# A change to a kernel

A Trainium2 kernel in raw Bass. Each change is traced through the code before it is run; then its result is given, and at the end why.

## The kernel

This version passes the check below. Parts that the changes do not touch are left out, as marked.

~~~python
from contextlib import ExitStack
import numpy as np
import concourse.bass as bass
from concourse import mybir
F32 = mybir.dt.float32
I32 = mybir.dt.int32
BF16 = mybir.dt.bfloat16
ALU = mybir.AluOpType
ACT = mybir.ActivationFunctionType
AX = mybir.AxisListType
P = 128
D = 128
G = 8
HALF = G // 2
SLOTS = 4
CHUNKS = 4
FIRST_CHUNK = 4
FAR = -1.0e38
# ... lines 19 to 24 stand in the diff
    return ap.to_broadcast(shape)
class Plan:
    def __init__(self, nc, ctx, x, src, edge_attr):
        self.N, self.E = x.shape[0], src.shape[0]
        tiles = -(-self.E // P)
        self.NG = -(-tiles // G)
        self.last_tiles = tiles - (self.NG - 1) * G
        self.TT = self.NG * G
        self.TB = -(-self.TT // P)
# ... lines 34 to 39 stand in the diff
            return ctx.enter_context(nc.sbuf_tensor(name, shape, dt))
        def dram(name, shape):
            return nc.dram_tensor(name, shape, F32, kind="Internal").ap()
        NB, TB, NP, TT = self.NB, self.TB, self.NP, self.TT
        self.banks = [ctx.enter_context(nc.psum_tensor(f"bank{b}", [P, 512], F32)) for b in range(8)]
        self.ident = sb("ident", [P, P])
        self.ident_b = sb("ident_b", [P, P], BF16)
        self.head8, self.head4 = sb("head8", [P, D]), sb("head4", [P, D])
# ... lines 48 to 61 left out
        self.whole_pen = sb("whole_pen", [P, TB * P])
        self.window_i = sb("window_i", [1, TB * P], I32)
        self.tile_last_i = sb("tile_last_i", [P, TB], I32)
# ... lines 65 to 70 stand in the diff
        self.row_tab = dram("row_tab", [2 * TB * P])
        self.gat_tab = dram("gat_tab", [NP, D + 16])
# ... lines 73 to 76 left out
        self.attr_tab = dram("attr_tab", [self.NG * P, G * P])
        self.part_tab = {H: dram(f"part_tab{H}", [TT * P, D + 2 * H]) for H in (8, 4)}
def wait(eng, sem, value):
    if isinstance(value, int) and value <= 0:
        return
    eng.wait_ge(sem, value)
def settle(eng, passed):
    eng.sem_inc(passed, 1)
class Stage:
# ... lines 86 to 90 left out
        self.left = shared["left"]
# ... lines 92 to 100 left out
    def indirect(self, name):
        return self.nc.alloc_semaphore(self.name(name))
# ... lines 103 to 110 left out
    def tensor(self, ctx, name, shape, dt=F32):
        return ctx.enter_context(self.nc.sbuf_tensor(self.name(name), shape, dt))
    def close(self):
        self.shared["left"] = list(self.used.values())
def chain(eng, sem):
    count = [0]
    def link(ins):
        count[0] += 1
        ins.then_inc(sem, 1)
        eng.wait_ge(sem, count[0])
    return link
def setup_graph(nc, pl, sems, x, src, dst, edge_weight, node_vec):
    sem = Stage(nc, sems)
    TB, NB = pl.TB, pl.NB
    E = pl.E
# ... lines 126 to 129 left out
    with ExitStack() as ctx:
        def sb(name, shape, dt=F32):
            return sem.tensor(ctx, name, shape, dt)
# ... lines 133 to 182 left out
        before = sb("before", [P, NB])
# ... lines 184 to 203 left out
        ps = pl.banks
        with nc.Block() as block:
# ... lines 206 to 253 left out
            def _(pool):
# ... lines 255 to 276 left out
                for half, (lo, hi) in enumerate(halves):
                    for b in range(lo, hi):
                        pool.indirect_dma_start(out=found[:, b, :], out_offset=None, in_=pl.dl_tab,
                                                in_offset=bass.IndirectOffsetOnAxis(ap=tb_i[:, b:b + 1], axis=0)
# ... lines 281 to 398 left out
            def _(pe):
                sem.clear_last(pe)
                def shift(bank, vals, n, done):
                    pe.matmul(ps[bank][:, 0:n], shift_m[:, :], vals[:, 0:n], start=True, stop=True)
                    pe.matmul(ps[bank][:, 64:64 + n - 1], corner_m[:, :], vals[:, 0:n - 1], start=True, stop=True
                              ).then_inc(done, 1)
                def prefix(bank, vals, n, done):
                    pe.matmul(ps[bank][:, 0:n], below_m[:, :], vals[:, 0:n], start=True, stop=True)
                    pe.matmul(ps[bank][:, 64:64 + n], ones_m[:, :], vals[:, 0:n], start=True, stop=True
                              ).then_inc(done, 1)
# ... lines 409 to 423 left out
                pe.transpose(ps[3][0:2 * TB, 0:P], tile_rows[:, :], pl.ident[:, :]).then_inc(rows_turned, 1)
                pe.wait_ge(dl_ready, 1)
                for n, tiles in enumerate((src_f, dl[:, :, P:2 * P], last_in_tile, weight)):
                    for half in range(2):
                        wait(pe, turned_used, 2 * n + half - 1)
# ... lines 429 to 438 left out
def edge_sweep(nc, pl, sems, kind, H, tab, q_tab, part_tab, last_rows, scale, w):
    sem = Stage(nc, sems)
    TW = tab.shape[1]
    QW = q_tab.shape[1]
    C = D // H
    R = G * H
    W = D + 2 * H
    NG = pl.NG
# ... lines 447 to 449 left out
    S = SLOTS
    act_builds = kind in ("tconv", "gatv2")
    with ExitStack() as ctx:
        def sb(name, shape, dt=F32):
            return sem.tensor(ctx, name, shape, dt)
# ... lines 455 to 474 left out
        if kind in ("gat", "tconv"):
            attr_t = [sb(f"attr_t{u}", [P, G * P]) for u in range(2 if kind == "gat" else S)]
# ... lines 477 to 483 left out
        small = pl.banks[5]
        alpha_t = small[0:R, 0:P]
# ... lines 486 to 492 stand in the diff
        neg_loaded = [sem(f"neg_loaded{u}") for u in range(S)]
        part_stored = [sem(f"part_stored{u}") for u in range(S)]
# ... lines 495 to 511 left out
        step = sem("score_step")
        STEPS = {"gat": 6, "gatv2": 4}.get(kind, 0)
        if kind in ("gat", "tconv"):
            attr_loaded = [sem(f"attr_loaded{u}") for u in range(S)]
# ... lines 516 to 525 left out
        ring = [(i, i // S, i % S) for i in range(NG + 3)]
        FIRST, LAST = 2 * S, (NG - 3) // S * S
        def bodies(eng, body):
            for i, k, u in ring[:NG + 3]:
                body(i, k, u, i)
        def near(i, k, u, n, d):
            return i + d, k + (u + d) // S, (u + d) % S, n + d
        def tiles_of(n):
# ... lines 534 to 539 stand in the diff
                window = [sp.alloc_register(sem.name(f"window{t}")) for t in range(G)]
                def load(i, k, u, n):
                    if n >= S:
                        wait(sp, q_done, (i - S + 1) * QB)
                    sp.load(window, pl.window_i[0:1, bass.ds(i * G, G)])
                    for t in range(G):
                        first = sp.snap(window[t], min_val=0, max_val=pl.NP)
                        sp.dma_start(qwin[u][:, t, :], q_tab[bass.ds(first, P), :]).then_inc(q_loaded[u], 16)
                    if n >= S:
                        wait(sp, max_done, i - S + 1)
                    marks = pl.neg_tab[bass.ds(i * G, G), :].unsqueeze(1)
                    sp.dma_start(neg[u][:, :], bc(marks, [G, H, 2 * P])).then_inc(neg_loaded[u], 16)
                    if kind == "tconv":
                        sp.dma_start(attr_t[u][:, :], pl.attr_tab[bass.ds(i * P, P), :]).then_inc(attr_loaded[u], 16)
                def load_messages(i, k, u, n):
                    if n >= S:
                        wait(sp, attr_turned, 2 * (i - S + 1))
# ... lines 557 to 567 left out
                    if pl.E > base + full * P:
                        sp.dma_start(attr[u][0:pl.E - base - full * P, full, 64:D],
                                     pl.edge_attr[base + full * P:pl.E, :]).then_inc(attr_loaded[u], 16)
                def store_parts(i, k, u, n):
                    wait(sp, part_copied, (i + 1) * NPAIR)
                    out = part_tab[bass.ds(i * (G * P), G * P), :].rearrange("(t p) w -> p t w", p=P)
                    sp.dma_start(out, part[u][:, :, :]).then_inc(part_stored[u], 16)
                def store_attr(i, k, u, n):
                    wait(sp, attr_copied, 2 * (i + 1))
                    sp.dma_start(pl.attr_tab[bass.ds(i * P, P), :], attr_t[u % 2][:, :]).then_inc(attr_stored[u % 2], 16)
                def body(*g):
# ... lines 579 to 582 left out
                        load_messages(*g)
                    if kind == "gat" and has(n, -3):
# ... lines 585 to 596 stand in the diff
            @block.gpsimd
            def _(pool):
                def gather(i, k, u, n):
                    if n >= S:
                        wait(pool, msg_done, 3 * (i - S + 1))
                    settle(pool, pool_passed)
                    for t in range(tiles_of(n)):
                        pool.indirect_dma_start(out=rows[u][:, t, :], out_offset=None, in_=tab,
                                                in_offset=bass.IndirectOffsetOnAxis(
                                                    ap=pl.src_col[:, i * G + t:i * G + t + 1], axis=0)
                                                ).then_inc(gathered[u], 16)
# ... lines 608 to 619 stand in the diff
                    wait(act, hot_turned, i + 1)
                    act.activation(hot_t[:, :, :], hot_ps[:, 0:G * P].rearrange("p (t e) -> p t e", t=G), ACT.Copy
                                   ).then_inc(hot_copied, 1)
                def cast_hot(i, k, u, n):
                    wait(act, hot_built, i + 1)
                    if n >= S:
                        wait(act, part_done, NPAIR * (i - S + 1))
                    act.activation(hot[u][:, :, :], hot_b[u % 2][:, :, :], ACT.Copy).then_inc(hot_cast, 1)
                def measure(i, k, u, n, half):
# ... lines 629 to 642 left out
                def exps(i, k, u, n):
# ... lines 644 to 646 left out
                    act.activation(prob[:, :], diff[:, :], ACT.Exp, scale=scale).then_inc(exp_done, 1)
                def copy_parts(i, k, u, n, c):
                    if n >= S and c == 0:
                        wait(act, part_stored[u], 16 * k)
# ... lines 651 to 657 left out
                def cosines(i, k, u, n):
                    wait(act, folded, i + 1)
                    if n >= S:
                        wait(act, attr_turned, 2 * (i - S + 1))
# ... lines 662 to 669 left out
                def body(*g):
# ... lines 671 to 692 left out
                    if kind == "gat" and u % 2 == 0:
                        for d in (-2, -1):
                            if has(n, d):
                                folds(*near(*g, d))
# ... lines 697 to 702 stand in the diff
                            measure(i, 0, i, i, half)
                        build_hot(i, 0, i, i)
# ... lines 705 to 708 left out
            def _(pe):
# ... lines 710 to 717 left out
                def spread(i, k, u, n, h):
# ... lines 719 to 731 left out
                                      attr_t[u][:, t * P:(t + 1) * P], w["We"][:, :], start=True, stop=True)
                    for t in range(h * per, (h + 1) * per):
# ... lines 734 to 742 stand in the diff
                    wait(pe, alpha_done, QB * (i + 1))
                    if n >= 1:
                        wait(pe, msg_done, 3 * i)
                    settle(pe, pe_passed)
                    pe.transpose(alpha_t, alpha[:, :, :].rearrange("p t h -> p (t h)"), pl.ident[:, :]
# ... lines 748 to 797 left out
            def _(v):
# ... lines 799 to 805 left out
                def maxima(i, k, u, n):
# ... lines 807 to 817 left out
                    v.tensor_tensor(diff[:, :], alpha_t, seg_max[:, :], ALU.subtract).then_inc(diff_done, 1)
                def stepper(i, done=0):
                    at = [done]
                    def then(ins):
                        at[0] += 1
                        ins.then_inc(step, 1)
                        wait(v, step, i * STEPS + at[0])
# ... lines 825 to 834 left out
                def scores(i, k, u, n, h):
# ... lines 836 to 843 left out
                    if kind == "tconv":
                        e = e_ps[h][:, :].rearrange("p (t d) -> p t d", t=HALF)
                        kv = rows[u][:, t0:t1, :].rearrange("p t (a d) -> p t a d", a=2)
                        v.tensor_tensor(kv, kv, bc(e.unsqueeze(2), [P, HALF, 2, D]), ALU.add).then_inc(e_used, 1)
# ... lines 848 to 860 left out
                def angles(i, k, u, n):
# ... lines 862 to 866 left out
                    then(v.tensor_tensor(rel[:, :], rows[u][:, :, D + H], pl.weight_col[:, bass.ds(i * G, G)], ALU.subtract))
                    then(v.tensor_tensor(ang[:, :, :], bc(rel[:, :].unsqueeze(2), [P, G, 64]),
                                         bc(Wt_ps.unsqueeze(1), [P, G, 64]), ALU.mult))
                    then(v.tensor_tensor(a3, ang[:, :, :], bc(bt_ps.unsqueeze(1), [P, G, 64]), ALU.add))
                    then(v.tensor_scalar(tn, a, float(1 / (2 * np.pi)), MAGIC, ALU.mult, ALU.add))
                    then(v.tensor_scalar(tn, tn, MAGIC, None, ALU.subtract))
                    then(v.scalar_tensor_tensor(a, tn, -TWO_PI_HIGH, a, ALU.mult, ALU.add))
                    if n >= S:
# ... lines 875 to 880 stand in the diff
                    if n >= 2:
                        wait(v, part_done, NPAIR * (i - 1))
                    vals = rows[u][:, :, TW - D:TW] if kind in ("tconv", "mha") else rows[u][:, :, 0:D]
                    p = prob_ps.rearrange("p (t h) -> p t h", h=H)
                    v.tensor_copy(out[:, :, D:D + H], p).then_inc(msg_done, 1)
# ... lines 886 to 891 stand in the diff
                def body(*g):
                    n = g[3]
                    if has(n, -1):
                        maxima(*near(*g, -1))
                    if kind == "gat":
                        if has(n):
                            angles(*g)
                        if n == NG - 1:
                            v.wait_ge(attr_turned, 2 * (NG - S))
                            v.memset(attr[(NG - 1) % S][:, :, 64:D], 0.0).then_inc(tail_zeroed, 1)
# ... lines 902 to 926 left out
                bodies(v, body)
        sem.close()
# ... lines 929 to 947 stand in the diff
        C = D // H
        head = pl.head8 if H == 8 else pl.head4
        part_tab = pl.part_tab[H]
# ... lines 951 to 957 left out
    with ExitStack() as ctx:
        def sb(name, shape, dt=F32):
            return sem.tensor(ctx, name, shape, dt)
        if merge:
            num, den, top = sb("num", [P, NT]), sb("den", [H, NT]), sb("top", [H, NT])
# ... lines 963 to 974 stand in the diff
            first_rows = part_tab.rearrange("(t r) w -> t (r w)", r=P)
            full_tiles = pl.TT // P * P
            own_got = [sem.lasting(f"own_gathered{c}")[0] for c in range(len(chunks))]
            turned_tiles, copied = sem("turned_tiles"), sem("copied")
            args_ready, exps_ready, spread = sem("args_ready"), sem("exps_ready"), sem("spread")
# ... lines 980 to 986 stand in the diff
            W1, b1, W2 = ffn
            PARTS = W1.shape[1] // P
# ... lines 989 to 993 left out
            hidden_ps, ffn_ps = ps[4:6], ps[6:8]
# ... lines 995 to 1035 left out
        def rows_ready(eng, c):
            if gat:
                eng.wait_ge(terms_ready, c + 1)
            else:
                eng.wait_ge(written, chunks[c][1] * len(groups))
        with nc.Block() as block:
            @block.sync
            def _(sp):
# ... lines 1044 to 1068 left out
                    sp.dma_start(t[:, :], a if len(a.shape) == 2 else a.partition_broadcast(P)).then_inc(pieces_loaded, 16)
                if merge:
                    def move_firsts(cols, done, load):
# ... lines 1072 to 1080 stand in the diff
                    move_firsts(W, firsts_loaded, True)
                    sp.wait_ge(firsts_joined, 1)
                    move_firsts(D + H, firsts_stored, False)
                    sp.wait_ge(firsts_stored, 16 * first_dmas)
                n_stored = 0
                for c, (lo, hi) in enumerate(chunks):
# ... lines 1087 to 1107 left out
            def _(pool):
                if merge:
                    gather_last(pool, pl, part_tab, last_rows, last_got, done_blocks, TB)
                    pool.wait_ge(firsts_stored, 16 * first_dmas)
                    for c, (lo, hi) in enumerate(chunks):
                        for b in range(lo, hi):
                            pool.indirect_dma_start(out=own[:, b, :], out_offset=None, in_=part_tab,
                                                    in_offset=bass.IndirectOffsetOnAxis(ap=pl.part_i[:, b:b + 1], axis=0)
                                                    ).then_inc(own_got[c], 16)
                if proj:
                    for c, (lo, hi) in enumerate(chunks):
                        if gat:
                            rows_ready(pool, c)
                        for b in range(lo, hi):
                            if not gat:
                                pool.wait_ge(written, (b + 1) * len(groups))
                            pool.indirect_dma_start(out=q_tab, out_offset=bass.IndirectOffsetOnAxis(
                                ap=pl.compact_i[:, b:b + 1], axis=0), in_=q_rows[:, b, :], in_offset=None
# ... lines 1126 to 1128 left out
            def _(pe):
                sem.clear_last(pe)
                if after == "norm":
                    pe.wait_ge(loaded, 16 * n_loads)
# ... lines 1133 to 1139 stand in the diff
                                ins = pe.transpose(ps[bank + half][0:n_rows, (g - a) * P:(g - a + 1) * P],
# ... lines 1141 to 1147 stand in the diff
                                      stop=True).then_inc(spread, 1)
                    pe.wait_ge(carried, 2)
                    for half, (a, b) in enumerate(HALVES):
                        for g in range(a, b):
# ... lines 1152 to 1158 stand in the diff
                    ins.then_inc(back, 1)
                if proj:
# ... lines 1161 to 1163 left out
                    def turn(b):
                        pe.wait_ge(block_ready, b + 1)
                        wait(pe, turned_copied, b - 1)
                        pe.transpose(in_ps[b % 2][:, 0:P], x_in[:, b, :], pl.ident[:, :]).then_inc(turned, 1)
# ... lines 1168 to 1177 left out
                def ffn_turn(b):
                    wait(pe, ffn_copied, b - 1)
                    pe.transpose(ps[b % 2][:, 0:P], pl.hn[:, b, :], pl.ident[:, :]).then_inc(ffn_turned, 1)
# ... lines 1181 to 1215 left out
            def _(act):
                def tiles():
                    n = 0
                    for to, n_rows, bank in ((num, P, 0), (den, H, 2), (top, H, 4)):
                        for half, (a, b) in enumerate(HALVES):
                            n += 1
                            act.wait_ge(turned_tiles, n)
                            act.activation(to[:, a * P:b * P], ps[bank + half][0:n_rows, 0:(b - a) * P], ACT.Copy
                                           ).then_inc(copied, 1)
                    act.wait_ge(args_ready, 1)
                    act.activation(keep_e[:, :], keep[:, :], ACT.Exp, scale=scale).then_inc(exps_ready, 1)
                    act.activation(take_e[:, :], take[:, :], ACT.Exp, scale=scale).then_inc(exps_ready, 1)
                    act.wait_ge(join_args, 1)
                    act.activation(f_own[:, :, :], d_own[:, :, :], ACT.Exp, scale=scale).then_inc(join_exps, 1)
                    act.activation(f_run[:, :, :], d_run[:, :, :], ACT.Exp, scale=scale).then_inc(join_exps, 1)
# ... lines 1231 to 1236 left out
                def elus(c):
                    lo, hi = chunks[c]
                    act.wait_ge(elu_args, c + 1)
                    act.activation(below[:, 0:hi - lo, :], below[:, 0:hi - lo, :], ACT.Exp).then_inc(elu_exps, 1)
                def ffn_copy(b):
                    act.wait_ge(ffn_turned, b + 1)
                    wait(act, hidden_done, b - 1)
                    act.activation(ffn_t[b % 2][:, :], ps[b % 2][:, 0:P], ACT.Copy).then_inc(ffn_copied, 1)
# ... lines 1245 to 1281 left out
                if after == "ffn":
                    for step in range(len(chunks) + 2):
# ... lines 1284 to 1289 left out
                        if step >= 2:
                            inputs(step - 2)
# ... lines 1292 to 1297 left out
            @block.vector
            def _(v):
# ... lines 1300 to 1327 stand in the diff
                    v.wait_ge(join_exps, 2)
# ... lines 1329 to 1335 stand in the diff
                                             bc(f_run[:, a:b, :].unsqueeze(3), [P, b - a, H, C]), ALU.mult))
                    link(v.tensor_tensor(first[:, :, D:D + H], s_own[:, :, :], s_run[:, :, :], ALU.add))
                    v.tensor_tensor(first[:, :, 0:D], first[:, :, 0:D], carry[:, :, :], ALU.add).then_inc(firsts_joined, 1)
                def join(c):
                    lo, hi = chunks[c]
                    n, s = hi - lo, slice(lo, hi)
                    v.wait_ge(own_got[c], 16 * n * (merges + 1))
# ... lines 1343 to 1428 left out
                if after == "norm":
                    v.wait_ge(cols_loaded, 32)
                    v.tensor_copy(beta_wide[:, :], bc(beta_col[:, :], [P, P])).then_inc(beta_ready, 1)
# ... lines 1432 to 1442 left out
                if after == "ffn":
                    v.wait_ge(vectors_loaded, 16 * len(vectors))
                    link(v.tensor_tensor(pl.x_sb[:, :, :], pl.x_sb[:, :, :], bc(rows[2][:, :].unsqueeze(1), [P, NB, D]), ALU.add))
                    for step in range(len(chunks) + 2):
                        if step < len(chunks):
                            join(step)
                            use(step).then_inc(ffn_ready, 1)
                        if 1 <= step <= len(chunks):
                            feed_forward(step - 1)
                            mean_and_spread(step - 1, pl.x_sb).then_inc(input_ready, 1)
# ... lines 1453 to 1470 left out
def gnn_kernel(nc, a, out):
    sems = {"sets": ([], []), "left": [], "lasting": {}, "stages": 0}
    with ExitStack() as ctx:
# ... lines 1474 to 1481 stand in the diff
        with ExitStack() as c:
            w = {k: tile(c, "gat_" + k, [P, 64]) for k in ("Wt", "bt")}
# ... lines 1484 to 1490 left out
        for n in "12":
            with ExitStack() as c:
                We = tile(c, "We" + n, [P, D])
                stage = dict(proj=conv(n), pieces=[(We, a["L1_gnn_We" + n])])
                if n == "1":
                    node_stage(nc, pl, sems, merge=parts, after="ffn", norm_input=True,
                               vectors=[a["L0_gnn_ln_gamma"], a["L0_gnn_ln_beta"], a["L0_gnn_b2"]],
                               ffn=(a["L0_gnn_W1"], a["L0_gnn_b1"], a["L0_gnn_W2"]), **stage)
                else:
                    node_stage(nc, pl, sems, merge=parts, after="hidden", **stage)
                parts = sweep("tconv", 4, pl.kv_tab, pl.q_tab, 32 ** -0.5, {"We": We})
        w = {k: a[f"L2_gnn_{k}"] for k in ("Wq", "bq", "Wk", "bk", "Wv", "bv", "Wr", "br")}
        node_stage(nc, pl, sems, merge=parts, after="stream", norm_input=True,
# ... lines 1504 to 1508 left out
        for n in "12":
            with ExitStack() as c:
# ... lines 1511 to 1513 left out
                if n == "1":
                    node_stage(nc, pl, sems, merge=parts, after="stream", norm_input=True, **stage)
                else:
                    node_stage(nc, pl, sems, merge=parts, after="norm", vectors=post("1"), **stage)
                parts = sweep("gatv2", 8, pl.xl_tab, pl.q_tab, 1.0, {"att": v})
        node_stage(nc, pl, sems, merge=parts, after="norm_stream", vectors=post("2"), out=out)
# ... lines 1520 to 1533 left out
~~~

## The check

Each version is built for the chip and then run in the instruction-level simulator with its race detector on. The run must end, and the outputs must be finite and agree with the reference within bounds. A version can fail by a data race, a semaphore race, a deadlock, NaN or inf, wrong values, a read of memory that it has not written, or a refusal by the build. The simulator fills memory that was never written with NaN and refuses most reads of bytes that still belong to an earlier tile.

## Change 1, to the kernel above

~~~diff
--- before.py
+++ after.py
@@ -19,6 +19,8 @@
 TINY = 1.0e-9
 EPS = 1.0e-5
 MAGIC = 12582912.0
+MERGE_LAG = 5
+MERGE_STEPS = 13
 TWO_PI_HIGH = 6.28125
 TWO_PI_LOW = float(2 * np.pi - 6.28125)
 def bc(ap, shape):
@@ -34,6 +36,10 @@
         self.NB = -(-self.N // P)
         self.NP = self.NB * P
         self.DL_W = 2 * P + 4
+        self.EARLY = 0
+        while (self.EARLY + 1) * (P // G) + MERGE_LAG + MERGE_STEPS <= self.NG + 3:
+            self.EARLY += 1
+        self.LATE = self.TB - self.EARLY
         self.edge_attr = edge_attr
         assert self.NG >= 16 and x.shape[1] == D
         def sb(name, shape, dt=F32):
@@ -65,6 +71,9 @@
         self.part_i = sb("part_i", [P, NB], I32)
         self.goes_on_pen = sb("goes_on_pen", [P, TB])
         self.has_edges = sb("has_edges", [P, NB])
+        self.num_run = sb("num_run", [P, 1 + P])
+        self.den_run = sb("den_run", [G, 1 + P])
+        self.top_run = sb("top_run", [G, 1 + P])
         self.compact_i = sb("compact_i", [P, NB], I32)
         self.dl_tab = dram("dl_tab", [TB * P, self.DL_W])
         self.neg_tab = dram("neg_tab", [TB * P, 2 * P])
@@ -486,7 +495,23 @@
         fwd = small[0:R, 3 * P:4 * P]
         prob_ps, max_ps = small[:, P:P + R], small[:, P + R:P + 2 * R]
         part_ps = [pl.banks[6], pl.banks[7]]
+        last = sb("last", [P, W])
+        first = sb("first", [P, W])
+        carry = sb("carry", [P, D])
+        num = sb("num", [P, P])
+        den = sb("den", [H, P])
+        keep, take = sb("keep", [H, P]), sb("take", [H, P])
+        den_in = sb("den_in", [P, H])
+        m_run, m_all = sb("m_run", [P, H]), sb("m_all", [P, H])
+        f_own, f_run = sb("f_own", [P, H]), sb("f_run", [P, H])
+        head = pl.head8 if H == 8 else pl.head4
+        turn_ps2 = small[:, 2 * P:3 * P]
         gathered = [sem.indirect(f"gathered{u}") for u in range(S)]
+        block_got = sem.indirect("block_got")
+        firsts_loaded, firsts_stored, firsts_joined = sem("firsts_loaded"), sem("firsts_stored"), sem("firsts_joined")
+        keep_args, keep_exps = sem("keep_args"), sem("keep_exps")
+        join_args, join_exps = sem("join_args"), sem("join_exps")
+        runs_ready, merge_step = sem("runs_ready"), sem("merge_step")
         last_got, passes = sem.lasting("last_gathered")
         done_blocks = (NG - 1) // (P // G)
         q_loaded = [sem(f"q_loaded{u}") for u in range(S)]
@@ -534,6 +559,12 @@
             return pl.last_tiles if n == NG - 1 else G
         def has(n, d=0):
             return 0 <= n + d < NG
+        def merging(n):
+            g, step = divmod(n - MERGE_LAG, P // G)
+            return (g - 1, step) if 1 <= g <= pl.EARLY and step < MERGE_STEPS else (0, -1)
+        def wait_parts(eng, end):
+            for u in range(S):
+                eng.wait_ge(part_stored[u], 16 * len(range(u, end * (P // G), S)))
         with nc.Block() as block:
             @block.sync
             def _(sp):
@@ -585,12 +616,22 @@
                         store_attr(*near(*g, -3))
                     if has(n, -2):
                         store_parts(*near(*g, -2))
+                    b, at = merging(n)
+                    rank0 = part_tab.rearrange("(t r) w -> t (r w)", r=P)[b * P:(b + 1) * P, :]
+                    if at == 0:
+                        wait_parts(sp, b + 1)
+                        wait(sp, firsts_stored, 16 * b)
+                        sp.dma_start(first[:, :], rank0[:, 0:W]).then_inc(firsts_loaded, 16)
+                    if at == MERGE_STEPS - 1:
+                        sp.wait_ge(firsts_joined, 2 * (b + 1))
+                        sp.dma_start(rank0[:, 0:D + H], first[:, 0:D + H]).then_inc(firsts_stored, 16)
                 load(0, 0, 0, 0)
                 load(1, 0, 1, 1)
                 bodies(sp, body)
                 for u in range(S):
                     count = len(range(u, NG, S))
                     sp.wait_ge(part_stored[u], 16 * count)
+                sp.wait_ge(firsts_stored, 16 * pl.EARLY)
                 if kind == "gat":
                     for u in range(2):
                         sp.wait_ge(attr_stored[u], 16 * len(range(u, NG, 2)))
@@ -608,12 +649,18 @@
                 def body(*g):
                     if has(g[3], 2):
                         gather(*near(*g, 2))
+                    b, at = merging(g[3])
+                    if at == 0:
+                        wait_parts(pool, b + 1)
+                        wait(pool, keep_args, b)
+                        pool.indirect_dma_start(out=last[:, :], out_offset=None, in_=part_tab[0:(b + 1) * P * P, :],
+                                                in_offset=bass.IndirectOffsetOnAxis(ap=pl.tile_last_i[:, b:b + 1], axis=0)
+                                                ).then_inc(block_got, 16)
                 gather(0, 0, 0, 0)
                 gather(1, 0, 1, 1)
                 bodies(pool, body)
-                for u in range(S):
-                    pool.wait_ge(part_stored[u], 16 * len(range(u, done_blocks * (P // G), S)))
-                gather_last(pool, pl, part_tab, last_rows, last_got, 0, done_blocks)
+                wait_parts(pool, done_blocks)
+                gather_last(pool, pl, part_tab, last_rows, last_got, pl.EARLY, done_blocks)
             @block.scalar
             def _(act):
                 def copy_hot(i, k, u, n):
@@ -697,6 +744,16 @@
                         for d in (-2, -1):
                             if has(n, d):
                                 cosines(*near(*g, d))
+                    merge(*merging(n - 2))
+                def merge(b, at):
+                    if at == 4:
+                        act.wait_ge(keep_args, b + 1)
+                        act.activation(keep[:, :], keep[:, :], ACT.Exp, scale=scale).then_inc(keep_exps, 1)
+                        act.activation(take[:, :], take[:, :], ACT.Exp, scale=scale).then_inc(keep_exps, 1)
+                    if at == 8:
+                        act.wait_ge(join_args, b + 1)
+                        act.activation(f_own[:, :], f_own[:, :], ACT.Exp, scale=scale).then_inc(join_exps, 1)
+                        act.activation(f_run[:, :], f_run[:, :], ACT.Exp, scale=scale).then_inc(join_exps, 1)
                 if act_builds:
                     for i in range(2):
                         for half in range(2):
@@ -734,9 +791,29 @@
                         ins = pe.matmul(q_ps[h][:, (t - h * per) * QW:(t - h * per + 1) * QW], hot_t[:, t, :],
                                         qwin[u][:, t, :], start=True, stop=True)
                     ins.then_inc(q_done, 1)
+                def merge(b, at):
+                    if at == 2:
+                        pe.wait_ge(block_got, 16 * (b + 1))
+                        pe.transpose(turn_ps2[:, :], last[:, 0:D], pl.ident[:, :])
+                    if at == 3:
+                        pe.transpose(turn_ps2[0:H, :], last[:, D:D + H], pl.ident[:, :])
+                    if at == 4:
+                        pe.transpose(turn_ps2[0:H, :], last[:, D + H:W], pl.ident[:, :])
+                    if at == 6:
+                        pe.wait_ge(keep_exps, 2 * (b + 1))
+                        pe.matmul(turn_ps2[:, :], head[0:H, :], take[:, :], start=True, stop=True)
+                    if at == 7:
+                        pe.matmul(turn_ps2[:, :], head[0:H, :], keep[:, :], start=True, stop=True)
+                    if at == 8:
+                        pe.wait_ge(runs_ready, 2 * (b + 1))
+                        pe.transpose(turn_ps2[:, 0:H], pl.den_run[0:H, 0:P], pl.ident[0:H, 0:H])
+                        pe.transpose(turn_ps2[:, H:2 * H], pl.top_run[0:H, 0:P], pl.ident[0:H, 0:H])
+                    if at == 10:
+                        pe.transpose(turn_ps2[:, :], pl.num_run[:, 0:P], pl.ident[:, :])
                 def turn_probs(i, k, u, n):
                     wait(pe, exp_done, i + 1)
                     settle(pe, pe_passed)
+                    merge(*merging(n))
                     pe.transpose(max_ps, seg_max[:, :], pl.ident[0:R, 0:R])
                     pe.transpose(prob_ps, prob[:, :], pl.ident[0:R, 0:R]).then_inc(prob_turned, 1)
                 def turn_alpha(i, k, u, n):
@@ -875,6 +952,57 @@
                         wait(v, cos_done, i - S + 1)
                     v.scalar_tensor_tensor(ang2[u][:, :, :].rearrange(fl), tn, -TWO_PI_LOW, a, ALU.mult, ALU.add
                                            ).then_inc(angle_done, 1)
+                def merge(b, at):
+                    pen = pl.whole_pen[0:H, b * P:(b + 1) * P]
+                    den_run, top_run = pl.den_run[0:H, :], pl.top_run[0:H, :]
+                    done = [19 * b + {2: 0, 3: 2, 4: 3, 6: 6, 7: 8, 8: 8, 10: 15}.get(at, 0)]
+                    def link(ins):
+                        done[0] += 1
+                        ins.then_inc(merge_step, 1)
+                        v.wait_ge(merge_step, done[0])
+                    if at == 2:
+                        for t, n_rows in ((pl.num_run, P), (pl.den_run, H), (pl.top_run, H)):
+                            if b == 0:
+                                ins = v.memset(t[0:n_rows, 0:1], 0.0)
+                            else:
+                                ins = v.tensor_copy(t[0:n_rows, 0:1], t[0:n_rows, P:P + 1])
+                        link(ins)
+                        link(v.tensor_copy(num[:, :], turn_ps2[:, :]))
+                    if at == 3:
+                        link(v.tensor_copy(den[:, :], turn_ps2[0:H, :]))
+                    if at == 4:
+                        top = turn_ps2[0:H, :]
+                        link(v.tensor_tensor_scan(top_run[:, 1:1 + P], pen, top, top_run[:, 0:1], ALU.add, ALU.max))
+                        link(v.tensor_tensor(keep[:, :], top_run[:, 0:P], pen, ALU.add))
+                        link(v.tensor_tensor(keep[:, :], keep[:, :], top_run[:, 1:1 + P], ALU.subtract))
+                        v.tensor_tensor(take[:, :], top, top_run[:, 1:1 + P], ALU.subtract).then_inc(keep_args, 1)
+                    if at == 6:
+                        v.wait_ge(keep_exps, 2 * (b + 1))
+                        link(v.tensor_tensor(num[:, :], turn_ps2[:, :], num[:, :], ALU.mult))
+                        link(v.tensor_tensor(den[:, :], den[:, :], take[:, :], ALU.mult))
+                        v.tensor_tensor_scan(den_run[:, 1:1 + P], keep[:, :], den[:, :], den_run[:, 0:1], ALU.mult, ALU.add
+                                             ).then_inc(runs_ready, 1)
+                    if at == 7:
+                        v.tensor_tensor_scan(pl.num_run[:, 1:1 + P], turn_ps2[:, :], num[:, :], pl.num_run[:, 0:1],
+                                             ALU.mult, ALU.add).then_inc(runs_ready, 1)
+                    if at == 8:
+                        v.wait_ge(firsts_loaded, 16 * (b + 1))
+                        link(v.tensor_tensor(m_run[:, :], turn_ps2[:, H:2 * H], bc(pl.goes_on_pen[:, b:b + 1], [P, H]), ALU.add))
+                        link(v.tensor_tensor(m_all[:, :], first[:, D + H:W], m_run[:, :], ALU.max))
+                        link(v.tensor_copy(den_in[:, :], turn_ps2[:, 0:H]))
+                        link(v.tensor_tensor(f_own[:, :], first[:, D + H:W], m_all[:, :], ALU.subtract))
+                        v.tensor_tensor(f_run[:, :], m_run[:, :], m_all[:, :], ALU.subtract).then_inc(join_args, 1)
+                    if at == 10:
+                        v.wait_ge(join_exps, 2 * (b + 1))
+                        x = first[:, 0:D].rearrange("p (h c) -> p h c", c=C)
+                        link(v.tensor_tensor(x, x, bc(f_own[:, :].unsqueeze(2), [P, H, C]), ALU.mult))
+                        link(v.tensor_tensor(den_in[:, :], den_in[:, :], f_run[:, :], ALU.mult))
+                        link(v.tensor_tensor(first[:, D:D + H], first[:, D:D + H], f_own[:, :], ALU.mult))
+                        link(v.tensor_tensor(carry[:, :].rearrange("p (h c) -> p h c", c=C),
+                                             turn_ps2[:, :].rearrange("p (h c) -> p h c", c=C),
+                                             bc(f_run[:, :].unsqueeze(2), [P, H, C]), ALU.mult))
+                        v.tensor_tensor(first[:, D:D + H], first[:, D:D + H], den_in[:, :], ALU.add).then_inc(firsts_joined, 1)
+                        v.tensor_tensor(first[:, 0:D], first[:, 0:D], carry[:, :], ALU.add).then_inc(firsts_joined, 1)
                 def messages(i, k, u, n):
                     out = msg[u % 2]
                     wait(v, prob_turned, i + 1)
@@ -886,6 +1014,7 @@
                     v.tensor_tensor(out[:, :, 0:D].rearrange("p t (h c) -> p t h c", c=C),
                                     vals.rearrange("p t (h c) -> p t h c", c=C),
                                     bc(p.unsqueeze(3), [P, G, H, C]), ALU.mult).then_inc(msg_done, 1)
+                    merge(*merging(n))
                     v.tensor_tensor(out[:, :, D + H:W], max_ps.rearrange("p (t h) -> p t h", h=H),
                                     bc(pl.last_col[:, bass.ds(i * G, G)].unsqueeze(2), [P, G, H]), ALU.mult
                                     ).then_inc(msg_done, 1)
@@ -929,19 +1058,21 @@
     return last_got, passes, done_blocks
 def gather_last(pool, pl, part_tab, last_rows, got, first, end):
     for g in range(first, end):
-        pool.indirect_dma_start(out=last_rows[:, g, :], out_offset=None, in_=part_tab[0:min(end * P, pl.TT) * P, :],
+        pool.indirect_dma_start(out=last_rows[:, g - pl.EARLY, :], out_offset=None, in_=part_tab[0:min(end * P, pl.TT) * P, :],
                                 in_offset=bass.IndirectOffsetOnAxis(ap=pl.tile_last_i[:, g:g + 1], axis=0)
                                 ).then_inc(got, 16)
 def node_stage(nc, pl, sems, merge=None, after=None, vectors=(), norm_input=False, proj=None, pieces=(), out=None,
                ffn=None):
     sem = Stage(nc, sems)
     TB, NB = pl.TB, pl.NB
-    NT = TB * P
+    E, L = pl.EARLY, pl.LATE
+    NT = L * P
     edges = [0] + [FIRST_CHUNK + -(-(NB - FIRST_CHUNK) * c // (CHUNKS - 1)) for c in range(CHUNKS)]
     chunks = list(zip(edges, edges[1:]))
     most = max(hi - lo for lo, hi in chunks)
     ps = pl.banks
-    HALVES = ((0, 4), (4, TB))
+    HALVES = ((0, min(4, L)),) if L <= 4 else ((0, 4), (4, L))
+    PARTS_IN = len(HALVES)
     if merge:
         H, scale, last_rows, (last_got, merges, done_blocks) = merge
         W = D + 2 * H
@@ -963,12 +1094,12 @@
             num_run, den_run, top_run = sb("num_run", [P, 1 + NT]), sb("den_run", [H, 1 + NT]), sb("top_run", [H, 1 + NT])
             keep, take = sb("keep", [H, NT]), sb("take", [H, NT])
             keep_e, take_e = sb("keep_e", [H, NT]), sb("take_e", [H, NT])
-            first = sb("first", [P, TB, W])
-            carry = sb("carry", [P, TB, D])
-            m_run, m_all = sb("m_run", [P, TB, H]), sb("m_all", [P, TB, H])
-            d_own, d_run = sb("d_own", [P, TB, H]), sb("d_run", [P, TB, H])
-            f_own, f_run = sb("f_own", [P, TB, H]), sb("f_run", [P, TB, H])
-            s_own, s_run = sb("s_own", [P, TB, H]), sb("s_run", [P, TB, H])
+            first = sb("first", [P, L, W])
+            carry = sb("carry", [P, L, D])
+            m_run, m_all = sb("m_run", [P, L, H]), sb("m_all", [P, L, H])
+            d_own, d_run = sb("d_own", [P, L, H]), sb("d_run", [P, L, H])
+            f_own, f_run = sb("f_own", [P, L, H]), sb("f_run", [P, L, H])
+            s_own, s_run = sb("s_own", [P, L, H]), sb("s_run", [P, L, H])
             own = sb("own", [P, NB, W])
             share, weight = sb("share", [P, NB, H]), sb("weight", [P, NB, H])
             att = pl.hn if after == "ffn" else own[:, :, 0:D]
@@ -980,7 +1111,7 @@
             carried, back = sem("carried"), sem("back")
             firsts_zeroed, firsts_loaded, firsts_joined = sem("firsts_zeroed"), sem("firsts_loaded"), sem("firsts_joined")
             firsts_stored, join_args, join_exps = sem("firsts_stored"), sem("join_args"), sem("join_exps")
-            first_dmas = (full_tiles > 0) + (pl.TT > full_tiles)
+            first_dmas = (full_tiles > E * P) + (pl.TT > full_tiles)
         stats, moments = sb("stats", [P, NB, 6]), sb("moments", [P, NB, 2])
         std, rstd, shift = sb("std", [P, NB]), sb("rstd", [P, NB]), sb("shift", [P, NB])
         if after == "ffn":
@@ -1072,9 +1203,10 @@
                         def move(tile, rows):
                             dst, src = (tile, rows) if load else (rows, tile)
                             sp.dma_start(dst, src).then_inc(done, 16)
-                        n = full_tiles // P
+                        n = full_tiles // P - E
                         if n:
-                            move(first[:, 0:n, 0:cols], first_rows[0:full_tiles, 0:cols].rearrange("(g p) w -> p g w", p=P))
+                            move(first[:, 0:n, 0:cols],
+                                 first_rows[E * P:full_tiles, 0:cols].rearrange("(g p) w -> p g w", p=P))
                         if pl.TT > full_tiles:
                             move(first[0:pl.TT - full_tiles, n, 0:cols], first_rows[full_tiles:pl.TT, 0:cols])
                     sp.wait_ge(firsts_zeroed, 1)
@@ -1133,7 +1265,7 @@
                     pe.wait_ge(beta_ready, 1)
                     pe.matmul(ps[7][:, 0:n_out * D], beta_wide[:, :], wcat[:, :], start=True, stop=True).then_inc(beta_done, 1)
                 if merge:
-                    pe.wait_ge(last_got, 16 * TB * (merges + 1))
+                    pe.wait_ge(last_got, 16 * L * (merges + 1))
                     for lo, hi, n_rows, bank in ((0, D, P, 0), (D, D + H, H, 2), (D + H, W, H, 4)):
                         for half, (a, b) in enumerate(HALVES):
                             for g in range(a, b):
@@ -1141,7 +1273,7 @@
                                                    last_rows[:, g, lo:hi], pl.ident[:, :])
                             ins.then_inc(turned_tiles, 1)
                     pe.wait_ge(exps_ready, 2)
-                    pe.wait_ge(copied, 6)
+                    pe.wait_ge(copied, 3 * PARTS_IN)
                     for f, bank in ((keep_e, 0), (take_e, 2)):
                         for half, (a, b) in enumerate(HALVES):
                             pe.matmul(ps[bank + half][:, 0:(b - a) * P], head[0:H, :], f[:, a * P:b * P], start=True,
@@ -1152,7 +1284,7 @@
                             ins = pe.transpose(ps[4 + half][:, (g - a) * P:(g - a + 1) * P], num_run[:, g * P:(g + 1) * P],
                                                pl.ident[:, :])
                         ins.then_inc(back, 1)
-                    for g in range(TB):
+                    for g in range(L):
                         pe.transpose(ps[6][:, 2 * g * H:(2 * g + 1) * H], den_run[:, g * P:(g + 1) * P], pl.ident[0:H, 0:H])
                         ins = pe.transpose(ps[6][:, (2 * g + 1) * H:(2 * g + 2) * H], top_run[:, g * P:(g + 1) * P],
                                            pl.ident[0:H, 0:H])
@@ -1300,28 +1432,32 @@
                 link = chain(v, dve)
                 def tiles():
                     v.memset(first[:, :, :], 0.0).then_inc(firsts_zeroed, 1)
-                    for t in (num_run, den_run, top_run):
-                        ins = v.memset(t[:, 0:1], 0.0)
+                    for t, left, n_rows in ((num_run, pl.num_run, P), (den_run, pl.den_run, H), (top_run, pl.top_run, H)):
+                        ins = v.tensor_copy(t[:, 0:1], left[0:n_rows, P:P + 1])
                     link(ins)
-                    v.wait_ge(copied, 6)
-                    link(v.tensor_tensor_scan(top_run[:, 1:1 + NT], pl.whole_pen[0:H, :], top[:, :], 0.0, ALU.add, ALU.max))
-                    link(v.tensor_tensor(keep[:, :], top_run[:, 0:NT], pl.whole_pen[0:H, :], ALU.add))
+                    pen = pl.whole_pen[0:H, E * P:TB * P]
+                    v.wait_ge(copied, 3 * PARTS_IN)
+                    link(v.tensor_tensor_scan(top_run[:, 1:1 + NT], pen, top[:, :], top_run[:, 0:1], ALU.add, ALU.max))
+                    link(v.tensor_tensor(keep[:, :], top_run[:, 0:NT], pen, ALU.add))
                     link(v.tensor_tensor(keep[:, :], keep[:, :], top_run[:, 1:1 + NT], ALU.subtract))
                     v.tensor_tensor(take[:, :], top[:, :], top_run[:, 1:1 + NT], ALU.subtract).then_inc(args_ready, 1)
                     v.wait_ge(exps_ready, 2)
                     link(v.tensor_tensor(den[:, :], den[:, :], take_e[:, :], ALU.mult))
-                    v.tensor_tensor_scan(den_run[:, 1:1 + NT], keep_e[:, :], den[:, :], 0.0, ALU.mult, ALU.add).then_inc(carried, 1)
-                    v.wait_ge(spread, 4)
+                    v.tensor_tensor_scan(den_run[:, 1:1 + NT], keep_e[:, :], den[:, :], den_run[:, 0:1], ALU.mult, ALU.add
+                                         ).then_inc(carried, 1)
+                    v.wait_ge(spread, 2 * PARTS_IN)
                     for half, (a, b) in enumerate(HALVES):
                         link(v.tensor_tensor(num[:, a * P:b * P], num[:, a * P:b * P], ps[2 + half][:, 0:(b - a) * P], ALU.mult))
-                    a = HALVES[0][1] * P
-                    link(v.tensor_tensor_scan(num_run[:, 1:1 + a], ps[0][:, 0:a], num[:, 0:a], 0.0, ALU.mult, ALU.add))
-                    v.tensor_tensor_scan(num_run[:, 1 + a:1 + NT], ps[1][:, 0:NT - a], num[:, a:NT], num_run[:, a:a + 1],
-                                         ALU.mult, ALU.add).then_inc(carried, 1)
-                    v.wait_ge(back, 3)
+                    for half, (a, b) in enumerate(HALVES):
+                        ins = v.tensor_tensor_scan(num_run[:, 1 + a * P:1 + b * P], ps[half][:, 0:(b - a) * P],
+                                                   num[:, a * P:b * P], num_run[:, a * P:a * P + 1], ALU.mult, ALU.add)
+                        if b < L:
+                            link(ins)
+                    ins.then_inc(carried, 1)
+                    v.wait_ge(back, PARTS_IN + 1)
                     v.wait_ge(firsts_loaded, 16 * first_dmas)
-                    into = ps[6][:, 0:2 * TB * H].rearrange("p (g k h) -> p g k h", k=2, h=H)
-                    link(v.tensor_tensor(m_run[:, :, :], into[:, :, 1, :], bc(pl.goes_on_pen[:, :].unsqueeze(2), [P, TB, H]), ALU.add))
+                    into = ps[6][:, 0:2 * L * H].rearrange("p (g k h) -> p g k h", k=2, h=H)
+                    link(v.tensor_tensor(m_run[:, :, :], into[:, :, 1, :], bc(pl.goes_on_pen[:, E:TB].unsqueeze(2), [P, L, H]), ALU.add))
                     link(v.tensor_tensor(m_all[:, :, :], first[:, :, D + H:W], m_run[:, :, :], ALU.max))
                     v.tensor_tensor(d_own[:, :, :], first[:, :, D + H:W], m_all[:, :, :], ALU.subtract)
                     v.tensor_tensor(d_run[:, :, :], m_run[:, :, :], m_all[:, :, :], ALU.subtract).then_inc(join_args, 1)
@@ -1329,7 +1465,7 @@
                     v.tensor_tensor(s_own[:, :, :], first[:, :, D:D + H], f_own[:, :, :], ALU.mult)
                     v.tensor_tensor(s_run[:, :, :], into[:, :, 0, :], f_run[:, :, :], ALU.mult)
                     x = first[:, :, 0:D].rearrange("p g (h c) -> p g h c", c=C)
-                    v.tensor_tensor(x, x, bc(f_own[:, :, :].unsqueeze(3), [P, TB, H, C]), ALU.mult)
+                    v.tensor_tensor(x, x, bc(f_own[:, :, :].unsqueeze(3), [P, L, H, C]), ALU.mult)
                     for half, (a, b) in enumerate(HALVES):
                         link(v.tensor_tensor(carry[:, a:b, :].rearrange("p g (h c) -> p g h c", c=C),
                                              ps[4 + half][:, 0:(b - a) * D].rearrange("p (g h c) -> p g h c", h=H, c=C),
@@ -1474,8 +1610,8 @@
         pl = Plan(nc, ctx, a["x"], a["src"], a["edge_attr_64"])
         def tile(c, name, shape):
             return c.enter_context(nc.sbuf_tensor(name, shape, F32))
-        last_flat = tile(ctx, "last_rows", [P, pl.TB * (D + 16)])
-        last_rows = {H: last_flat[:, 0:pl.TB * (D + 2 * H)].rearrange("p (g w) -> p g w", w=D + 2 * H) for H in (8, 4)}
+        last_flat = tile(ctx, "last_rows", [P, pl.LATE * (D + 16)])
+        last_rows = {H: last_flat[:, 0:pl.LATE * (D + 2 * H)].rearrange("p (g w) -> p g w", w=D + 2 * H) for H in (8, 4)}
         def sweep(kind, H, tab, q_tab, scale, w):
             return H, scale, last_rows[H], edge_sweep(nc, pl, sems, kind, H, tab, q_tab, pl.part_tab[H], last_rows[H], scale, w)
         setup_graph(nc, pl, sems, a["x"], a["src"], a["dst"], a["edge_weight"], a["node_vec"])
~~~

### Trace

1. Diff, in order.
 - Constants `MERGE_LAG = 5`, `MERGE_STEPS = 13`; `EARLY`/`LATE` in `Plan`; new SBUF `num_run`, `den_run`, `top_run`.
 - `edge_sweep`: SBUF `last`, `first`, `carry`, `num`, `den`, `keep`, `take`, `den_in`, `m_*`, `f_*`; `turn_ps2`, columns 256..383 of bank 5; semaphores `block_got`, `firsts_*`, `keep_*`, `join_*`, `runs_ready`, `merge_step`.
 - `merging`, `wait_parts`; SP loads and stores `first`; Pool gathers `last`; ACT, PE and DVE each get a `merge`.
 - `gather_last` starts at `pl.EARLY`; `node_stage` is resized from `TB` to `L`, with carries seeded from the runs.

2. Schedule. P // G is 16. For block b, `merging(n)` gives step `at` at n = 21 + 16b + at. For b=0, step 0 is n=21, step 2 is n=23, step 8 is n=29, step 10 is n=31, step 12 is n=33. The while loop stops with 16·EARLY + 15 <= NG. The old `HALVES = ((0, 4), (4, TB))` and its second scan over `NT - a` columns point to TB above 4, so NG above 64 and EARLY at least 3. Blocks are therefore merged in every sweep.

3. Does the last block get all its steps? Step 10 of block EARLY-1 falls on n = 16·EARLY + 15, which must be below NG for `messages(n)` to run. At NG = 16·EARLY + 15 exactly it would be missed. The edge count is not printed, so this stays a conditional concern.

4. Are the parts there when the block is fetched? For b=0, SP and Pool run `wait_parts(…, 1)` in body 21: groups 0..15, each slot u has 4 stores, so 64 per `part_stored[u]`. SP issued `store_parts(15)` in body 17. The full count is awaited, and the Trainium skill's DMA page says only the full increment means the data has landed. `last` is refilled only after `wait(pool, keep_args, b)`, which DVE raises at step 4 after PE's three transposes of `last`. `first` is reloaded only after `firsts_stored` reaches 16b. Both reuses close.

5. Does bank 5 have a PE write against a DVE read? `alpha_t` is columns 0..127, `prob_ps` and `max_ps` lie within 128..255, `fwd` is 384..511, so `turn_ps2` at 256..383 overlaps none of these. PE's `merge` runs in `turn_probs(n)` before the transposes that raise `prob_turned`; DVE's `messages(n)` waits `prob_turned`, i + 1, first. DVE's merge sits before the third `msg_done` increment, and `turn_alpha` of the next group waits `msg_done, 3 * i`. The Trainium skill's PSUM page says VectorE is strict FIFO and matmuls complete in program order, so those two edges cover the reads. Every PE write to bank 5 in the sweep, old or new, is a transpose or a matmul with `start=True, stop=True`, so clearing the bank's bits costs no partial sum.

6. Do ACT's waits reach back? ACT body n serves `merging(n - 2)`. Step 4 for b=0 is group 25, served in body 27; it waits `keep_args` 1, raised by DVE in `messages(25)`. PE needs `keep_exps` 2 at group 27, later. `join_args` at group 29 and `join_exps` at group 31 have the same two-group distance. The exact body offsets of `messages` and `exps` are left out; nothing printed makes a cycle.

7. The DVE link counter now. `done = [19 * b + {2: 0, 3: 2, 4: 3, 6: 6, 7: 8, 8: 8, 10: 15}.get(at, 0)]`, and each `link` adds one to `done[0]`, increments `merge_step` by one and runs `v.wait_ge(merge_step, done[0])`. Does each starting value equal the links already issued? For b=0:
 - Step 2: `link(ins)` stands outside the three-tile loop, so one, then `num`: total 2. Step 3 starts at 2, agrees.
 - Step 3: `den`: total 3. Step 4 starts at 3, agrees.
 - Step 4: the scan, `keep`, `keep`: total 6; `take` goes to `keep_args`. Step 6 starts at 6, agrees.
 - Step 6: `num`, `den`: total 8; the scan goes to `runs_ready`. Steps 7 and 8 start at 8, agree; step 7 links nothing.
 - Step 8: `m_run`, `m_all`, `den_in`, `f_own`: total 12; `f_run` goes to `join_args`.
 - Step 10 starts at 15. The real value is 12.

8. Could step 8 have seven links? Its lines are five instructions, four of them in `link`. `tensor_tensor` and `tensor_copy` each take one `then_inc(merge_step, 1)`. `merge_step` is a new name made in this sweep, and the only increment of it is inside this `link`; the other engines' merges never name it. Step 10 has four links, so the per-block total is 16, against the 19 in `19 * b`. The table and the body disagree by three.

9. Following it. At group 31, DVE first passes `join_exps` >= 2, then issues the `x` multiply, whose increment brings `merge_step` to 13, then waits for `done[0]` = 16. Only DVE could raise it further, and DVE stands on that wait. `firsts_joined` stays 0, the third `msg_done` of group 31 never comes, PE holds in `turn_alpha(32)`, and SP never completes its later stores. The sweep cannot end.

10. Does something break earlier than group 31? `num_run[:, 0:1]` and its two companions are memset at b=0 before the scans read them; columns 1..128 are written by the scans before PE reads columns 0..127 at steps 8 and 10. `first` is waited for at `firsts_loaded` 16. Each DVE instruction has at most one PSUM tensor: step 6 pairs `turn_ps2` with SBUF `num`, and the scan at step 7 does likewise. Pool touches only SBUF and DRAM. Those lines hold.

11. The node stage, briefly. With L <= 4 there is one half: `copied` 3, `spread` 2, `back` 2, matching `PARTS_IN`. `last_got` counts L blocks per pass. These counts agree, though the sweep never gets there.

12. Weighing. The end-of-loop boundary in step 3 depends on an unseen size. The count at step 10 is wrong on every schedule for block 0, and nothing printed fails before it. The forecast is a hang on DVE at `v.wait_ge(merge_step, 16)` with the semaphore at 13.

Verdict before the run: it deadlocks (chance of passing: 3 in 100).

### Result

The version deadlocked.

~~~text
DeadlockException: Deadlock detected!
simulate(): machine quiescent with 11 timeline(s) still parked — deadlock:
  Core 0: DVE waits for an instruction of its own.
  Core 0: DVE is stuck at I-19837 (TensorTensor, kernel.py:999): stage_semaphore_1_8 (Sem108) is 13 and must be >= 16. DVE I-19837 (TensorTensor, kernel.py:999) would add 1, but DVE is stuck at it; 466 more instructions would add to it.
  Core 0: PE is stuck at I-14790 (EventSemaphore, just before kernel.py:824): stage_semaphore_1_28 (Sem130) is 32 and must be >= 33. DVE I-19850 (TensorScalarPtr, kernel.py:911) would add 1, but comes 8 instructions after I-19837, where DVE is stuck; 1045 more instructions would add to it.
  Core 0: ACT is stuck at I-11138 (EventSemaphore, just before kernel.py:694): stage_semaphore_1_32 (Sem157) is 32 and must be >= 33. DVE I-19862 (TensorTensor, kernel.py:895) would add 1, but comes 16 instructions after I-19837, where DVE is stuck; 555 more instructions would add to it.
  C
~~~

## Trying a fix

Steps 7 to 9 found it: DVE's `TensorTensor` at kernel.py:999 is the `x` multiply, and Sem108 is `merge_step`, at 13 against 16. The PE and ACT waits of 33 lie behind DVE; the message is cut. Step 10 must start at 12, blocks advance by 16.

~~~diff
--- before.py
+++ after.py
@@ -956,5 +956,5 @@
                     pen = pl.whole_pen[0:H, b * P:(b + 1) * P]
                     den_run, top_run = pl.den_run[0:H, :], pl.top_run[0:H, :]
-                    done = [19 * b + {2: 0, 3: 2, 4: 3, 6: 6, 7: 8, 8: 8, 10: 15}.get(at, 0)]
+                    done = [16 * b + {2: 0, 3: 2, 4: 3, 6: 6, 7: 8, 8: 8, 10: 12}.get(at, 0)]
                     def link(ins):
                         done[0] += 1
~~~

Step 10 now waits for 13 to 16, and block 1 starts from the real 16, so every link waits for a count its own increment reaches. The patch adds no memory or semaphore. The hang may have hidden another fault: Pool's gather of the next block names `part_tab` from row 0 without waiting for `firsts_stored`, and the check may call that a race. The unprinted size could also drop a last step 10. A pass is somewhat more likely than not. Chance of passing: 62 in 100.

The patched version passed the check.

The pass confirms the 16 links of a block; the patched version was not run on a chip. The patch cures the fault, drops no wait and gives up nothing. The cause's "`TensorTensor` at kernel.py:999 is the `x` multiply" is false: line 999 is the `den_in` multiply, held by the wait of the `x` link one line above. The race that the forecast feared at Pool's gather was not reported; the pass does not cover other graph sizes.

## Why change 1 failed

The rule comes from the code: a `wait_ge` on a semaphore that the waiting engine alone raises must name no more than that engine has already issued. Before the change the sweep's `stepper` already waited for `i * STEPS + at[0]`, with a hand-written `STEPS` as its stride; the change adds a second tally with a table of starting counts. The node stage's `chain` counts its own links in `count[0]`, so its tally cannot drift from its increments. A chip would likely hang too: the Trainium skill's page on debugging hangs lists unsatisfiable semaphore waits as a cause.

The trace in hindsight. Steps 7 to 9 decided it.

Step 9 leaves the blocking wait of `turn_alpha(32)` unnamed. The message has PE at 32, needing 33, which fits `alpha_done` (likely) and not `msg_done`, whose bound there is 96.

Step 6 rested partly on left-out body offsets, as it said. Step 3's doubt at NG = 16·EARLY + 15 stands unchanged in the patched version. There DVE would miss the last step 10, while SP's last step still waits for `firsts_joined`, so the pass shows that the tested size is not that one.

To carry over. When waits are computed from a hand-written table of starting counts, count the increments of each step and of a whole block, and compare both with the table and its per-block stride.
